# A change to a kernel

A Trainium2 kernel in raw Bass. Each change is traced through the code before it is run; then its result is given, and at the end why.

## The inputs

From the reference program:

~~~python
kernel_name = 'mk_adaln_d1_jaxref_r8_43ea11'
~~~

The reference program's inputs, by name, type and shape:

~~~text
L0_attn_x: float32 [4, 512, 256]
L0_attn_wq: float32 [256, 256]
L0_attn_wk: float32 [256, 64]
L0_attn_wv: float32 [256, 64]
L0_attn_wo: float32 [256, 256]
L0_ffn_gate_w: float32 [16, 256]
L0_ffn_expert_up_w: float32 [16, 352, 256]
L0_ffn_expert_down_w: float32 [16, 256, 176]
L0_ffn_shared_up_w: float32 [704, 256]
L0_ffn_shared_down_w: float32 [256, 352]
L0_c: float32 [4, 256]
L0_wmod: float32 [256, 1536]
~~~

## The kernel

This version passes the check below. Parts that the changes do not touch are left out, as marked.

~~~python
from contextlib import ExitStack
import numpy as np
import concourse.bass as bass
from concourse import mybir
P = 128
ALU = mybir.AluOpType
ACT = mybir.ActivationFunctionType
AX = mybir.AxisListType
F32 = mybir.dt.float32
I32 = mybir.dt.int32
U32 = mybir.dt.uint32
BF16 = mybir.dt.bfloat16
B, T, D = 4, 512, 256
NH, NKV, HD = 32, 8, 8
REP = NH // NKV
DC = D // P
QT = T // P
NT = B * QT
# ... lines 19 to 28 stand in the diff
EPS = 1e-5
NEG = -1e30
REGION = B * T + P
TILES = B * T * TOPK // P + E - 1
ROW = D + 1 + E
DUMMY = E * REGION
ARENA = 40448
SCALE = float(HD) ** -0.5
# ... lines 37 to 43 stand in the diff
    y_sum = [nc.dram_tensor(f"y_sum{i}", (B * T + P, D), F32, kind="Internal").ap() for i in range(2)]
    y_parts = nc.dram_tensor("y_parts", (2, 2, GH, REP, HD, T), F32, kind="Internal").ap()
    with ExitStack() as ctx:
        def sb(name, shape, dt=F32):
            return ctx.enter_context(nc.sbuf_tensor(name, shape, dt))
        def sem(name):
            return ctx.enter_context(nc.semaphore(name))
        bank = ctx.enter_context(nc.psum_tensor("bank", [P, 8, 512], F32))
        ident = sb("ident", [P, P])
        ident_bf = sb("ident_bf", [P, P], BF16)
        mask_qk = sb("mask_qk", [P, REP, P], BF16)
        earlier = sb("earlier", [P, E, E], BF16)
# ... lines 56 to 62 stand in the diff
        mod = sb("mod", [P, 2 * DC, B])
        wo_sb = sb("wo_sb", [P, 2, D])
        ln_st = sb("ln_st", [P, QT, 6])
        ln_mv = sb("ln_mv", [P, QT, 2])
        ln_sd = sb("ln_sd", [P, QT])
        ln_rs = sb("ln_rs", [P, QT])
        arena = sb("arena", [P, ARENA])
        def region(start):
            place = [start]
            def take(*dims, dt=F32):
                n = int(np.prod(dims))
                words = n // 2 if dt == BF16 else n
                piece = arena[:, place[0]:place[0] + words]
                place[0] += words
                assert place[0] <= arena.shape[1]
                if dt != F32:
                    piece = piece.bitcast(dt)
                names = "abcd"[:len(dims)]
                return piece.rearrange(f"p ({' '.join(names)}) -> p {' '.join(names)}", **dict(zip(names, dims)))
            return take
        take = region(0)
# ... lines 84 to 98 left out
        take = region(0)
# ... lines 100 to 107 left out
        gsgn = take(2, D)
        hT = take(DC, T)
# ... lines 110 to 138 stand in the diff
        taken = sb("taken", [P, E])
        slot_f = sb("slot_f", [P, QT, TOPK])
        slots = sb("slots", [P, NT, TOPK], U32)
# ... lines 142 to 149 left out
        def at(t, i):
            if isinstance(i, int):
                return t[i]
# ... lines 153 to 159 stand in the diff
            misc_ready misc_free nm_copy nm_res_done nm_split den_ready rden_ready y_ready prod_ready x2_ready
            lg_done lg_sb lgt_done lg_ready soft exp_l route chain pchain inverted
            p_ready zero_done h2_ready numbered gate_in wu_in wd_in wd_zero ws_in filled sh_up sh_silu sh_a sh_down ys_ready
# ... lines 163 to 176 left out
        def layer_norm(dve, b, to, turned=0):
# ... lines 178 to 185 left out
            dve.wait_ge(s["ln_sdev"], b + 1)
            nc.vector.reciprocal(ln_rs[:, :], ln_sd[:, :]).then_inc(s["soft"], 2)
# ... lines 188 to 196 left out
        q_in = [[sem(f"q_in{h}_{q}") for q in range(QT)] for h in range(2)]
        k_in = [s["k_in0"], s["k_in1"]]
# ... lines 199 to 206 left out
        with nc.Block() as block:
            @block.sync
            def _(sp):
                def load_x(b):
                    sp.dma_start(X[:, b * QT:b * QT + QT, :], x[b].rearrange("(t p) d -> p t d", p=P)).then_inc(x_in[b], 16)
                sp.dma_start(c_sb, c_t.rearrange("(c p) b -> p c b", p=P)).then_inc(s["c_in"], 16)
                load_x(0)
                wm = wmod.rearrange("(c p) n -> p c n", p=P)
                sp.dma_start(wmod_sb[:, :, 0:GA * P], wm[:, :, 0:GA * P]).then_inc(s["wm_in"], 16)
                sp.dma_start(wq_sb, wq.rearrange("(c p) n -> p c n", p=P)).then_inc(s["w_in"], 16)
                sp.dma_start(wk_sb, wk.rearrange("(c p) n -> p c n", p=P)).then_inc(s["w_in"], 16)
                sp.dma_start(wv_sb, wv.rearrange("(c p) n -> p c n", p=P)).then_inc(s["w_in"], 16)
                load_x(1)
                sp.dma_start(wmod_sb[:, :, GA * P:], wm[:, :, GA * P:]).then_inc(s["wg_in"], 16)
# ... lines 221 to 226 stand in the diff
                    for h in range(2):
                        for j in range(PARTS):
                            mine = parts[i][:, h, j, :].unsqueeze(1).to_broadcast([P, PARTS, T])
# ... lines 230 to 233 left out
                    if b == 1:
                        sp.wait_ge(q_out[0], 16 * STORES)
                        sp.wait_ge(s["cleared_q"], 1)
# ... lines 237 to 245 left out
            def _(gp):
                n = [0]
                def step(ins):
                    n[0] += 1
                    ins.then_inc(s["pchain"], 1)
                    gp.wait_ge(s["pchain"], n[0])
# ... lines 252 to 269 left out
                step(nc.gpsimd.affine_select(out=mask_qk[:, :, :], in_=mask_qk[:, :, :], compare_op=ALU.is_ge,
                                             fill=NEG, base=0, pattern=[[0, REP], [-1, P]], channel_multiplier=1))
# ... lines 272 to 276 left out
                step(nc.gpsimd.affine_select(out=before_bf[:, :], in_=before_bf[:, :], compare_op=ALU.is_gt,
                                             fill=0.0, base=0, pattern=[[1, P]], channel_multiplier=-1))
                step(nc.gpsimd.affine_select(out=earlier[:, :, :], in_=earlier[:, :, :], compare_op=ALU.is_gt,
                                             fill=0.0, base=0, pattern=[[1, E], [-1, E]], channel_multiplier=0))
                at_ = 0
# ... lines 282 to 287 left out
            def _(act):
                def deviation(b):
                    act.wait_ge(s["ln_stats"], b + 1)
                    nc.scalar.activation(ln_sd[:, :], ln_mv[:, :, 1], ACT.Sqrt,
                                         bias=eps[:, :]).then_inc(s["ln_sdev"], 1)
# ... lines 293 to 323 left out
            def _(dve):
# ... lines 325 to 343 left out
                nc.vector.tensor_copy(mod[:, SA:SA + DC, :], mod_ps[:, SA:SA + DC, :]).then_inc(s["mod_used"], 1)
                nc.vector.tensor_scalar(mod[:, CA:CA + DC, :], mod_ps[:, CA:CA + DC, :], 1.0, None,
                                        ALU.add).then_inc(s["mod_used"], 1)
                nc.vector.tensor_copy(sc_bc, sc_sb.unsqueeze(3).to_broadcast([P, DC, B, P])).then_inc(s["sc_bcast"], 1)
# ... lines 348 to 360 left out
            def _(pe):
                def turn(b):
                    pe.wait_ge(s["xn_ready"], b + 1)
                    if b > 0:
                        pe.wait_ge(s["h_ready"], DC * b)
                    for c in range(DC):
                        for i in range(QT):
                            last = nc.tensor.transpose(bank[:, c, i * P:i * P + P], xn[:, i, c * P:c * P + P], ident[:, :])
                    last.then_inc(s["tr_done"], 1)
                pe.wait_ge(s["wm_in"], 16)
                pe.wait_ge(s["silu_c"], 1)
                for m in range(2 * DC):
                    for c in range(DC):
                        last = nc.tensor.matmul(bank[:, 7, m * B:m * B + B], wmod_sb[:, c, m * P:m * P + P],
                                                sc_sb[:, c, :], start=(c == 0), stop=(c == DC - 1),
                                                skip_group_check=True)
# ... lines 377 to 380 left out
                for b in range(B):
# ... lines 382 to 392 left out
                    for i in range(QT):
                        for c in range(DC):
                            last = nc.tensor.matmul(bank[:, 5, i * 64:i * 64 + 64], hT[:, c, i * P:i * P + P],
                                                    wv_sb[:, c, :], start=(c == 0), stop=(c == DC - 1),
                                                    skip_group_check=True)
# ... lines 398 to 428 left out
        y_in = [sem("y_in0"), sem("y_in1")]
# ... lines 430 to 434 left out
        def fetch_values(sp, b, h):
# ... lines 436 to 438 left out
            for k in range(2):
                sp.dma_start(Yp[k][:, :], y_parts[h, k].rearrange("g r d t -> (g r d) t")).then_inc(y_in[h], 16)
        def invert(dve, b, h, q):
            dve.wait_ge(y_in[h], 32 * b + 32)
            nc.vector.reciprocal(Yp[1][:, q * P:q * P + P], Yp[1][:, q * P:q * P + P]).then_inc(s["inverted"], 1)
# ... lines 444 to 449 stand in the diff
                def load_kv(b, h):
                    load_k(sp, b, h, K, k_in[h])
                    sp.dma_start(Vc[h][:, :, :, :],
                                 V[:, bass.ds(b * QT, QT), h * GH:h * GH + GH, :]).then_inc(k_in[h], 16)
# ... lines 454 to 503 left out
            def _(pe):
# ... lines 505 to 535 left out
                def weigh_values(b, h, q):
# ... lines 537 to 539 left out
                    for kt in range(q + 1):
                        for g in range(GH):
                            last = nc.tensor.matmul(bank[32 * g:32 * g + 32, OBANK, :], Vc[h][:, kt, g, :],
                                                    pool[:, q % 2, g * QT + kt, :], start=(kt == 0), stop=(kt == q),
                                                    skip_group_check=True)
# ... lines 545 to 591 left out
            def _(act):
                def out_of_psum(b, h, q):
                    m = 4 * (2 * b + h) + q
                    act.wait_ge(s["av_done"], 2 + m + 1)
                    if q == 0:
                        act.wait_ge(y_out[h], 128 * b + 16)
                    nc.scalar.activation(O[h][:, :, q * P:q * P + P],
                                         bank[:, OBANK, :].rearrange("p (r t) -> p r t", r=REP),
                                         ACT.Copy).then_inc(s["o_free"], 1)
                def half(b, h, back=True):
                    u = 2 * b + h
                    for q in range(QT):
                        act.wait_ge(s["av_done"], 4 * u + q + 1)
                        for g in range(GH):
# ... lines 606 to 615 left out
                            elif g == 2 and back:
                                out_of_psum(*prev(b, h), QT - 1)
                half(0, 0, back=False)
                with act.Fori(0, B - 1) as b:
# ... lines 620 to 625 stand in the diff
                def mask(b, h, q, g):
                    unit = E_TOT * (2 * b + h) + E_AT[q, g] + E_UNITS[q] // GH
# ... lines 628 to 632 left out
                def split(b, h, q, use):
# ... lines 634 to 641 left out
                    nc.gpsimd.tensor_tensor(nm_res[:, :], row[:, :], to[:, 0, :], ALU.subtract).then_inc(s["nm_split"], 1)
# ... lines 643 to 646 left out
                    nc.gpsimd.tensor_tensor(to[:, 2, :], nm_res[:, :], to[:, 1, :], ALU.subtract).then_inc(s["nm_split"], 1)
# ... lines 648 to 664 left out
            def _(dve):
# ... lines 666 to 670 left out
                def maxima(b, h, q, g):
                    u = 2 * b + h
                    heads, n = s_banks(q)
                    for k in range(REP // heads):
                        unit = S_TOT * u + S_AT[q, g] + k
                        dve.wait_ge(s["s_ready"], unit + 1)
                        at_ = g * REP + k * heads
# ... lines 678 to 685 left out
                def residual(b, w, use):
# ... lines 687 to 690 left out
                    nc.vector.tensor_tensor(prod[:, :, :], bank[:, MISC, :].rearrange("p (i d) -> p i d", i=2), g1,
                                            ALU.mult).then_inc(s["misc_free"], 1)
                    dve.wait_ge(s["misc_free"], 1 + use + 1)
                    nc.vector.tensor_tensor(xt, xt, prod[:, :, :], ALU.add).then_inc(s["x2_ready"], 1)
# ... lines 695 to 715 left out
                half(0, 0, back=False)
                with dve.Fori(0, B - 1) as b:
# ... lines 718 to 723 stand in the diff
                          ("tile128", TILES), ("partition", 1)):
            PLACE[name] = counts[:, at_:at_ + num]
            at_ += num
        ys_out = [s["ys_out0"], s["ys_out1"]]
        def turn_banks(b):
            return ((0, 1), 2) if b == 0 else ((3, 4), 5) if b == 1 else ((7, 6), 7)
# ... lines 730 to 744 stand in the diff
                sp.dma_start(y_sum[0][NT * P:, :], fill[:, 0:D]).then_inc(s["y_zero"], 16)
# ... lines 746 to 755 stand in the diff
                        with sp.Fori(0, E) as e:
                            row = sp.value_load(pad_row[0:1, bass.ds(e, 1)], min_val=0, max_val=DUMMY - P)
                            sp.dma_start(x_rows[bass.ds(row, P), :], fill[:, :]).then_inc(s["pad_out"], 16)
                    for h in range(2):
                        sp.wait_ge(s["ys_ready"], 2 * n + h + 1)
                        at_ = n * T + 2 * h * P
                        sp.dma_start(y_sum[0][at_:at_ + 2 * P, :].rearrange("(t p) d -> p t d", p=P),
                                     y_shared[:, h]).then_inc(ys_out[h], 16)
            @block.gpsimd
            def _(gp):
                nc.gpsimd.memset(fill[:, :], 0.0).then_inc(s["numbered"], 1)
                gp.wait_ge(s["numbered"], 1)
                nc.gpsimd.tensor_scalar(fill[:, D:D + 1], PLACE["partition"], float(B * T), None,
                                        ALU.add).then_inc(s["filled"], 1)
                nc.gpsimd.tensor_copy(rows[:, :, D], PLACE["token"]).then_inc(s["numbered"], 1)
                nc.gpsimd.tensor_copy(taken[:, :], PLACE["first"]).then_inc(s["numbered"], 1)
                nc.gpsimd.memset(w_down[1], 0.0).then_inc(s["wd_zero"], 1)
                gp.wait_ge(s["numbered"], 3)
                for m in range(B):
                    gp.wait_ge(s["routed"], m + 1)
                    for i in range(QT):
                        for k in range(TOPK):
                            t = m * QT + i
                            gp.indirect_dma_start(x_rows, bass.IndirectOffsetOnAxis(ap=slots[:, t, k:k + 1], axis=0),
                                                  rows[:, t, :], None).then_inc(s["rows_out"], 16)
# ... lines 781 to 795 stand in the diff
                    last.then_inc(s["tr_done"], 1)
                def logits(b):
                    _, k2 = turn_banks(b)
                    pe.wait_ge(s["h_ready"], DC * (B + b) + DC)
                    for i in range(QT):
                        for c in range(DC):
                            t = b * T + i * P
                            last = nc.tensor.matmul(bank[:, k2, i * E:i * E + E], h2T[:, c, t:t + P], gate_sb[:, c, :],
# ... lines 804 to 844 stand in the diff
                    for i in range(1, QT):
                        nc.tensor.matmul(bank[:, 6, i * E:QT * E], ones_bf[:, :], flat[:, 0:(QT - i) * E],
                                         start=False, stop=(i == QT - 1), skip_group_check=True)
                    for i in range(QT):
                        last = nc.tensor.matmul(bank[:, 6, QT * E:QT * E + E], ones_bf[:, :],
                                                flat[:, i * E:i * E + E], start=False, stop=(i == QT - 1),
                                                skip_group_check=True)
                    last.then_inc(s["pos_done"], 1)
                def project_last(w):
                    if w == 0:
                        pe.wait_ge(s["y_ready"], 1 + 2 * B)
                    else:
                        pe.wait_ge(s["pos_used"], 1)
                    for i in range(2):
                        t = (2 * w + i) * P
                        for h in range(2):
# ... lines 861 to 894 stand in the diff
                    for c, k in enumerate((k0, k1)):
                        nc.scalar.activation(h2T[:, c, b * T:b * T + T], bank[:, k, :],
                                             ACT.Copy).then_inc(s["h_ready"], 1)
                    act.wait_ge(s["lg_done"], b + 1)
                    nc.scalar.activation(logit[:, b * QT:b * QT + QT, :],
                                         bank[:, k2, 0:QT * E].rearrange("p (i e) -> p i e", i=QT),
                                         ACT.Copy).then_inc(s["lg_ready"], 1)
# ... lines 902 to 935 stand in the diff
                def step(ins):
                    count[0] += 1
                    ins.then_inc(s["route"], 1)
                    dve.wait_ge(s["route"], count[0])
# ... lines 940 to 943 left out
                def before(v, k, to):
# ... lines 945 to 949 left out
                    step(nc.vector.tensor_tensor(greater, other, mine, ALU.is_gt))
                    step(nc.vector.tensor_tensor(equal, other, mine, ALU.is_equal))
# ... lines 952 to 961 stand in the diff
                    step(nc.vector.tensor_tensor(score, expd, over(inv, E), ALU.mult))
                    by_group = score.rearrange("p t (g e) -> p t g e", g=G)
                    step(nc.vector.tensor_reduce(tmp[:, :, 0:G], by_group, AX.X, ALU.max))
                    before(tmp, G, rank)
                    step(nc.vector.tensor_scalar(tmp[:, :, 0:G], rank[:, :, 0:G], float(TOPG), None, ALU.is_lt))
                    step(nc.vector.tensor_tensor(msk.rearrange("p t (g e) -> p t g e", g=G), by_group,
                                                 tmp[:, :, 0:G].unsqueeze(3).to_broadcast([P, QT, G, E // G]),
                                                 ALU.mult))
                    before(msk, E, rank)
                    if m > 0:
                        dve.wait_ge(s["pos_done"], m)
                    nc.vector.tensor_scalar(sel_bf[:, :, :], rank, float(TOPK), None,
                                            ALU.is_lt).then_inc(s["sel_ready"], 1)
                    step(nc.vector.tensor_scalar(sel, rank, float(TOPK), None, ALU.is_lt))
                    step(nc.vector.tensor_tensor(w, msk, sel, ALU.mult))
                    step(nc.vector.tensor_reduce(kept, w, AX.X, ALU.add))
                    step(nc.vector.tensor_scalar(mx, kept, 1e-20, None, ALU.add))
                    step(nc.vector.reciprocal(inv, mx))
                    step(nc.vector.tensor_tensor(rows[:, m * QT:m * QT + QT, D + 1:ROW], w, over(inv, E), ALU.mult))
                def place(m):
# ... lines 982 to 984 left out
                    nc.vector.tensor_tensor(taken[:, :], taken[:, :], bank[:, 6, QT * E:QT * E + E],
                                            ALU.add).then_inc(s["pos_used"], 1)
                    dve.wait_ge(s["pos_used"], m + 1)
# ... lines 988 to 990 left out
                                                 ALU.is_equal))
                    step(nc.vector.tensor_tensor(big[:, :, :, :], big[:, :, :, :], pos.unsqueeze(2).to_broadcast(wide),
# ... lines 993 to 1019 stand in the diff
                    t = (B - 1) * QT + 2 * w
                    nc.vector.tensor_tensor(prod[:, :, :], bank[:, 7 - w, :].rearrange("p (i d) -> p i d", i=2), g1,
                                            ALU.mult).then_inc(s["added"], 1)
                    dve.wait_ge(s["added"], 2 * w + 1)
# ... lines 1024 to 1037 stand in the diff
                    step(nc.vector.tensor_tensor(n, taken[:, :], PLACE["first"], ALU.subtract))
                    square = [P, E, E]
                    ee = cmp[0][:, 0:E, :]
# ... lines 1041 to 1055 left out
                                                        in1=PLACE["tile128"][0:1], op0=ALU.mult, op1=ALU.add))
                    step(nc.vector.scalar_tensor_tensor(out=tab[:, 1, :], in0=tab[:, 0, :], scalar=float(REGION),
                                                        in1=tab[:, 2, :], op0=ALU.mult, op1=ALU.add))
# ... lines 1059 to 1084 stand in the diff
        scat = [s["scat0"], s["scat1"]]
        back = [sem(f"y_back{b}") for b in range(B)]
        with nc.Block() as block:
# ... lines 1088 to 1094 left out
            def _(sp):
# ... lines 1096 to 1100 left out
                sp.wait_ge(s["rows_out"], 16 * NT * TOPK)
# ... lines 1102 to 1127 left out
            def _(pe):
# ... lines 1129 to 1136 left out
                def up(t, i, e):
                    w = w_up.rearrange("p e c n -> p (e c n)")
                    pe.wait_ge(s["xT_ready"], 2 + t + 1)
                    pe.wait_ge(s["a_ready"], t + 1)
                    for c in range(DC):
                        last = nc.tensor.matmul(bank[:, 2 + i % 2, 0:2 * I], xT[i % 2][:, c, :],
                                                w[:, bass.ds(e * (DC * 2 * I) + c * 2 * I, 2 * I)],
                                                start=(c == 0), stop=(c == DC - 1))
                    last.then_inc(s["up_done"], 1)
# ... lines 1146 to 1151 left out
                def down(t, i, e):
                    pe.wait_ge(s["aT_ready"], 2 + t + 1)
                    pe.wait_ge(s["yo_ready"], t + 1)
                    for c in range(2):
                        w = w_down[c].rearrange("p e n -> p (e n)")
                        last = nc.tensor.matmul(bank[:, 6 + i % 2, 0:D], actT[i % 2][:, c, :],
                                                w[:, bass.ds(e * D, D)], start=(c == 0), stop=(c == 1))
                    last.then_inc(s["dn_done"], 1)
# ... lines 1160 to 1191 left out
            def _(act):
# ... lines 1193 to 1197 left out
                def silu(t, i):
                    act.wait_ge(s["up_done"], 2 + t + 1)
                    act.wait_ge(s["ta_done"], t + 1)
                    nc.scalar.activation(act_g[i % 2], bank[:, 2 + i % 2, 0:I], ACT.Silu).then_inc(s["silu_done"], 1)
# ... lines 1202 to 1220 left out
            def _(dve):
# ... lines 1222 to 1234 left out
                def gated(t, i):
                    dve.wait_ge(s["silu_done"], 2 + t + 1)
                    nc.vector.tensor_tensor(act_g[i % 2], bank[:, 2 + i % 2, I:2 * I], act_g[i % 2],
                                            ALU.mult).then_inc(s["a_ready"], 1)
# ... lines 1239 to 1262 left out
                for b in range(B):
# ... lines 1264 to 1271 left out
                    nc.vector.tensor_tensor(x_b, x_b, y_back[:, b, 0], ALU.add).then_inc(s["fin"], 1)
            @block.gpsimd
            def _(gp):
                def add_rows(t, i, done):
# ... lines 1276 to 1279 left out
                    gp.indirect_dma_start(y_sum[i % 2], bass.IndirectOffsetOnAxis(ap=token_no[i % STEPS][:, :], axis=0),
                                          yo[i % STEPS], None, compute_op=ALU.add).then_inc(scat[i % 2], 16)
                gp.wait_ge(s["y_zero"], 32)
                for h in range(2):
                    gp.wait_ge(ys_out[h], 16 * B)
# ... lines 1285 to 1291 left out
def kernel(L0_attn_x, L0_attn_wq, L0_attn_wk, L0_attn_wv, L0_attn_wo, L0_ffn_gate_w, L0_ffn_expert_up_w,
# ... lines 1293 to 1296 left out
    def cols(w, *dims, order):
        a = np.asarray(w)
        n = a.shape[0]
        return a.reshape(n, *dims).transpose(0, *(1 + i for i in order)).reshape(n, -1)
# ... lines 1301 to 1313 stand in the diff
    args = [nc.dram_tensor(k, v.shape, mybir.dt.from_np(v.dtype), kind="ExternalInput").ap() for k, v in arrays.items()]
    out = nc.dram_tensor("out", (B, T, D), F32, kind="ExternalOutput").ap()
# ... lines 1316 to 1318 left out
~~~

## The check

Each version is built for the chip and then run in the instruction-level simulator with its race detector on. The run must end, and the outputs must be finite and agree with the reference within bounds. A version can fail by a data race, a semaphore race, a deadlock, NaN or inf, wrong values, a read of memory that it has not written, or a refusal by the build. The simulator fills memory that was never written with NaN and refuses most reads of bytes that still belong to an earlier tile.

## Change 1, to the kernel above

~~~diff
--- before.py
+++ after.py
@@ -19,10 +19,9 @@
 GH = NKV // 2
 HH = NH // 2
 E, I = 16, 176
-NE = E + 2
 G, TOPG, TOPK = 4, 2, 4
 I1 = I - P
-LO = 64
+SCHUNKS = (P, P, 2 * I - 2 * P)
 PARTS = 3
 PR = PARTS * PARTS * HD
 KR = 96
@@ -37,7 +36,7 @@
 S_UNITS = [GH * n for n in (1, 2, 4, 4)]
 E_UNITS = [GH * n for n in (1, 1, 2, 2)]
 SA, CA, GA, SB, CB, GB = (DC * n for n in range(6))
-def adaln_block(nc, x, wq, wk, wv, wo, gate_t, up_t, down_t, c_t, wmod, out):
+def adaln_block(nc, x, wq, wk, wv, wo, gate_t, up_t, down_t, shared_up_t, shared_down_t, c_t, wmod, out):
     q_parts = nc.dram_tensor("q_parts", (B, 2, PARTS, PARTS, HD, HH, T), BF16, kind="Internal").ap()
     k_parts = nc.dram_tensor("k_parts", (B, 2, PARTS, PARTS, HD, GH, T), BF16, kind="Internal").ap()
     x_rows = nc.dram_tensor("x_rows", (DUMMY + P, ROW), F32, kind="Internal").ap()
@@ -56,7 +55,6 @@
         before_bf = sb("before_bf", [P, P], BF16)
         ones_bf = sb("ones_bf", [P, P], BF16)
         counts = sb("counts", [P, 3 * E + TOPK + 2 * TILES + 1])
-        counts_i = sb("counts_i", [P, 3 * E + TOPK + 2 * TILES + 1], I32)
         eps = sb("eps", [P, 1])
         X = sb("X", [P, NT, D])
         gate_bc = sb("gate_bc", [P, B, 4, D])
@@ -110,29 +108,33 @@
         res = take(3, T)
         parts = [take(3, PARTS, T, dt=BF16) for i in range(2)]
         xn = take(QT, D)
+        counts_i = take(3 * E + TOPK + 2 * TILES + 1).bitcast(I32)
         take = region(0)
         y_back = take(B, 2, QT, D)
         take = region(0)
         w_up = take(E, DC, 2 * I)
         h2T = take(DC, B * T)
-        gate_sb = take(DC, E)
-        lgT = take(T)
         w_down = [take(E, D) for c in range(2)]
+        ws_up = take(DC, 4 * I)
+        ws_down = take(3, D)
+        fill = take(ROW)
+        take = region(26624)
         rows = take(NT, ROW)
-        fill = take(ROW)
-        ws_up = take(2, DC, 2 * I)
-        ws_down = take(2, 2, D)
         y_shared = take(2, 2, D)
         cmp = [take(TILES + 1, E, dt=BF16) for i in range(2)]
-        sg = [take(2, T) for i in range(2)]
-        tail = region(ARENA - 4096)
-        aT = [tail(2, 2, T) for i in range(2)]
+        sg = [take(T) for k in range(3)]
+        aT = [take(3, T) for i in range(2)]
         tail = region(ARENA - 4096)
         xt = [tail(ROW) for i in range(4)]
         xT = [tail(DC, P) for i in range(2)]
         act_g = [tail(I) for i in range(2)]
         actT = [tail(2, P) for i in range(2)]
         yo = [tail(D) for i in range(4)]
+        gate_sb = sb("gate_sb", [P, DC, E])
+        norm_st = sb("norm_st", [P, NT, 6])
+        norm_mv = sb("norm_mv", [P, NT, 2])
+        norm_sd = sb("norm_sd", [P, NT])
+        norm_rs = sb("norm_rs", [P, NT])
         logit = sb("logit", [P, NT, E])
         rt = sb("rt", [P, 8, QT, E])
         sel_bf = sb("sel_bf", [P, QT, E], BF16)
@@ -153,7 +155,7 @@
             a, *rest = "abcdefgh"[:len(t.shape) - 1]
             rest = " ".join(rest)
             return t[bass.ds(i, 1)].rearrange(f"o {a} {rest} -> (o {a}) {rest}")
-        names = """norm2 y_mm added w_in wm_in wg_in cleared_q c_in wo_in const_done silu_c sc_bcast mod_done mod_used gate_mm gate_used v_ones
+        names = """norm2 y_mm added norm_st norm_mv centred inverse_sd w_in wm_in wg_in cleared_q c_in wo_in const_done silu_c sc_bcast mod_done mod_used gate_mm gate_used v_ones
             ln_stats ln_sdev xn_ready tr_done h_ready qkv_done qkv_high v_done res1 mid_done res2 low_done
             q_out qkv_free
             q_in0 q_in1 k_in0 k_in1 k0_in0 k0_in1 nm_in s_ready s_free st_ready st_free av_done o_free
@@ -221,6 +223,7 @@
                 load_x(2)
                 load_x(3)
                 sp.dma_start(wo_sb[:, :, :], wo.rearrange("(s p) n -> p s n", p=P)).then_inc(s["wo_in"], 16)
+                sp.dma_start(gate_sb[:, :, :], gate_t.rearrange("(c p) e -> p c e", p=P)).then_inc(s["gate_in"], 16)
                 for b in range(B):
                     i = b % 2
                     sp.wait_ge(s["low_done"], b + 1)
@@ -444,6 +447,34 @@
         def normalise(dve, b, h):
             dve.wait_ge(s["inverted"], 4 * (2 * b + h) + 4)
             nc.vector.tensor_tensor(Y[h][:, :], Yp[0][:, :], Yp[1][:, :], ALU.mult).then_inc(s["y_ready"], 1)
+        def norm_start(dve, b0, b1):
+            for t in range(b0 * QT, b1 * QT):
+                last = nc.vector.bn_stats(norm_st[:, t, :], X[:, t, :])
+            last.then_inc(s["norm_st"], 1)
+            dve.wait_ge(s["norm_st"], 1 + (b0 > 0))
+            for t in range(b0 * QT, b1 * QT):
+                last = nc.vector.bn_aggr(norm_mv[:, t, :], norm_st[:, t, :])
+            last.then_inc(s["norm_mv"], 1)
+            dve.wait_ge(s["norm_mv"], 1 + (b0 > 0))
+            for t in range(b0 * QT, b1 * QT):
+                last = nc.vector.scalar_tensor_tensor(out=rows[:, t, 0:D], in0=X[:, t, :], scalar=norm_mv[:, t, 0:1],
+                                                      in1=gate_bc[:, t // QT, 3, :], op0=ALU.subtract, op1=ALU.mult)
+            last.then_inc(s["centred"], 1)
+        def deviation(act, b0, b1):
+            act.wait_ge(s["norm_mv"], 1 + (b0 > 0))
+            nc.scalar.activation(norm_sd[:, b0 * QT:b1 * QT], norm_mv[:, b0 * QT:b1 * QT, 1], ACT.Sqrt,
+                                 bias=eps[:, :]).then_inc(s["ln_sdev"], 1)
+        def norm_end(dve, b0, b1):
+            dve.wait_ge(s["ln_sdev"], B + 1 + (b0 > 0))
+            nc.vector.reciprocal(norm_rs[:, b0 * QT:b1 * QT], norm_sd[:, b0 * QT:b1 * QT]).then_inc(s["inverse_sd"], 1)
+            dve.wait_ge(s["centred"], 1 + (b0 > 0))
+            dve.wait_ge(s["inverse_sd"], 1 + (b0 > 0))
+            for t in range(b0 * QT, b1 * QT):
+                last = nc.vector.scalar_tensor_tensor(out=rows[:, t, 0:D], in0=rows[:, t, 0:D],
+                                                      scalar=norm_rs[:, t:t + 1], in1=gate_bc[:, t // QT, 2, :],
+                                                      op0=ALU.mult, op1=ALU.add)
+                if t % QT == QT - 1:
+                    last.then_inc(s["norm2"], 1)
         with nc.Block() as block:
             @block.sync
             def _(sp):
@@ -620,6 +651,7 @@
                     half(b, 1)
                     half(b + 1, 0)
                 half(B - 1, 1)
+                deviation(act, 0, B - 1)
                 out_of_psum(B - 1, 1, QT - 1)
             @block.gpsimd
             def _(gp):
@@ -718,6 +750,9 @@
                     half(b, 1)
                     half(b + 1, 0)
                 half(B - 1, 1, nxt=False)
+                dve.wait_ge(k_in[1], 32 * B)
+                norm_start(dve, 0, B - 1)
+                norm_end(dve, 0, B - 1)
         PLACE = {}
         at_ = 0
         for name, num in (("first", E), ("k128", E), ("token", NT), ("slot", TOPK), ("tile", TILES),
@@ -730,15 +765,10 @@
         with nc.Block() as block:
             @block.sync
             def _(sp):
-                sp.dma_start(gate_sb, gate_t.rearrange("(c p) e -> p c e", p=P)).then_inc(s["gate_in"], 16)
-                for c in range(2):
-                    sp.dma_start(ws_up[:, :, c, :],
-                                 up_t[E:E + 2, c * P:c * P + P, :].rearrange("e p n -> p e n")).then_inc(s["ws_in"], 16)
+                sp.dma_start(ws_up, shared_up_t.rearrange("(c p) n -> p c n", p=P)).then_inc(s["ws_in"], 16)
                 fetch_values(sp, B - 1, 1)
-                sp.dma_start(ws_down[:, :, 0, :],
-                             down_t[E:E + 2, 0:P, :].rearrange("e p n -> p e n")).then_inc(s["ws_in"], 16)
-                sp.dma_start(ws_down[LO:LO + I1, :, 1, :],
-                             down_t[E:E + 2, P:I, :].rearrange("e p n -> p e n")).then_inc(s["ws_in"], 16)
+                for k, w in enumerate(SCHUNKS):
+                    sp.dma_start(ws_down[0:w, k, :], shared_down_t[k * P:k * P + w, :]).then_inc(s["ws_in"], 16)
                 sp.wait_ge(s["filled"], 1)
                 zeros = fill[:, 0:D].unsqueeze(1).to_broadcast([P, NT + 1, D])
                 sp.dma_start(y_sum[1].rearrange("(t p) d -> p t d", p=P), zeros).then_inc(s["y_zero"], 16)
@@ -746,10 +776,10 @@
                 sp.dma_start(x_rows[DUMMY:, :], fill[:, :]).then_inc(s["pad_out"], 16)
                 for c in range(DC):
                     sp.dma_start(w_up[:, :, c, :],
-                                 up_t[0:E, c * P:c * P + P, :].rearrange("e p n -> p e n")).then_inc(s["wu_in"], 16)
-                sp.dma_start(w_down[0], down_t[0:E, 0:P, :].rearrange("e p n -> p e n")).then_inc(s["wd_in"], 16)
+                                 up_t[:, c * P:c * P + P, :].rearrange("e p n -> p e n")).then_inc(s["wu_in"], 16)
+                sp.dma_start(w_down[0], down_t[:, 0:P, :].rearrange("e p n -> p e n")).then_inc(s["wd_in"], 16)
                 sp.wait_ge(s["wd_zero"], 1)
-                sp.dma_start(w_down[1][0:I1], down_t[0:E, P:I, :].rearrange("e p n -> p e n")).then_inc(s["wd_in"], 16)
+                sp.dma_start(w_down[1][0:I1], down_t[:, P:I, :].rearrange("e p n -> p e n")).then_inc(s["wd_in"], 16)
                 for n in range(B):
                     if n == B - 1:
                         sp.wait_ge(s["run_done"], 1)
@@ -781,15 +811,11 @@
             @block.tensor
             def _(pe):
                 def turn(b):
-                    (k0, k1), k2 = turn_banks(b)
-                    pe.wait_ge(s["norm2"], 4 * b + 4)
+                    (k0, k1), _ = turn_banks(b)
+                    pe.wait_ge(s["norm2"], b + 1)
+                    if b == B - 1:
+                        pe.wait_ge(s["ys_ready"], 2)
                     for c, k in enumerate((k0, k1)):
-                        if b >= 2 and c == 0:
-                            pe.wait_ge(s["ys_ready"], 1) if b == 3 else pe.wait_ge(s["added"], 1)
-                        if b >= 2 and c == 1:
-                            pe.wait_ge(s["pos_used"], b - 1)
-                            if b == 2:
-                                pe.wait_ge(s["added"], 3)
                         for i in range(QT):
                             last = nc.tensor.transpose(bank[:, k, i * P:i * P + P],
                                                        rows[:, b * QT + i, c * P:c * P + P], ident[:, :])
@@ -804,41 +830,38 @@
                                                     start=(i == 0 and c == 0), stop=(c == DC - 1),
                                                     skip_group_check=True)
                     last.then_inc(s["lg_done"], 1)
-                def up(n, j):
-                    v = 2 * n + j
-                    if v >= 2:
-                        pe.wait_ge(s["sh_a"], v - 1)
-                    b0 = 3 * (v % 2)
-                    for k, (c0, w, at_) in enumerate(((0, P, 0), (I, P, 0), (P, I1, 0), (I + P, I1, LO))):
+                def up(n, k):
+                    v = 3 * n + k
+                    if n > 0:
+                        pe.wait_ge(s["sh_a"], v - 2)
+                    w = SCHUNKS[k]
+                    for i in range(2):
+                        c0 = i * 2 * I + k * P
                         for c in range(DC):
-                            last = nc.tensor.matmul(bank[at_:at_ + w, b0 + min(k, 2), :], ws_up[:, j, c, c0:c0 + w],
-                                                    h2T[:, c, n * T:n * T + T], start=(c == 0),
-                                                    stop=(c == DC - 1), skip_group_check=True)
+                            last = nc.tensor.matmul(bank[0:w, 2 * k + i, :], ws_up[:, c, c0:c0 + w],
+                                                    h2T[:, c, n * T:n * T + T], start=(c == 0), stop=(c == DC - 1))
                     last.then_inc(s["sh_up"], 1)
                 def down(n, h):
-                    pe.wait_ge(s["sh_a"], 2 * n + 2)
+                    pe.wait_ge(s["sh_a"], 3 * n + 3)
+                    if n > 0:
+                        pe.wait_ge(s["ys_ready"], 2 * n - 1 + h)
                     if h == 0:
-                        pe.wait_ge(s["lg_ready"], min(n + 3, B))
-                        if n > 0:
-                            pe.wait_ge(s["ys_ready"], 2 * n - 1)
-                    else:
-                        pe.wait_ge(s["pos_used"], n + 1)
-                        pe.wait_ge(s["h_ready"], DC * (B + min(n + 3, B)))
+                        pe.wait_ge(s["lg_ready"], 3 if n == 0 else B)
+                    elif n < B - 1:
+                        pe.wait_ge(s["pos_used"], n + 2)
                     for i in range(2):
                         tok = (2 * h + i) * P
-                        for j in range(2):
-                            nc.tensor.matmul(bank[:, 7 - h, i * D:i * D + D], aT[n % 2][:, j, 0, tok:tok + P],
-                                             ws_down[:, j, 0, :], start=(i == 0 and j == 0), stop=False,
-                                             skip_group_check=True)
-                            last = nc.tensor.matmul(bank[:, 7 - h, i * D:i * D + D],
-                                                    aT[n % 2][LO:LO + I1, j, 1, tok:tok + P],
-                                                    ws_down[LO:LO + I1, j, 1, :], start=False, stop=(j == 1),
+                        for k, w in enumerate(SCHUNKS):
+                            last = nc.tensor.matmul(bank[:, 7 - h, i * D:i * D + D], aT[n % 2][0:w, k, tok:tok + P],
+                                                    ws_down[0:w, k, :], start=(i == 0 and k == 0), stop=(k == 2),
                                                     skip_group_check=True)
                     last.then_inc(s["sh_down"], 1)
                 def positions(m):
                     pe.wait_ge(s["sel_ready"], m + 1)
-                    if m > 0:
-                        pe.wait_ge(s["ys_ready"], 2 * m)
+                    if m == 1:
+                        pe.wait_ge(s["added"], 3)
+                    if m > 1:
+                        pe.wait_ge(s["ys_ready"], 2 * m - 2)
                     flat = sel_bf[:, :, :].rearrange("p t e -> p (t e)")
                     nc.tensor.matmul(bank[:, 6, 0:QT * E], before_bf[:, :], flat, start=True, stop=False,
                                      skip_group_check=True)
@@ -861,34 +884,32 @@
                             last = nc.tensor.matmul(bank[:, 7 - w, i * D:i * D + D], Y[h][:, t:t + P], wo_sb[:, h, :],
                                                     start=(h == 0 and i == 0), stop=(h == 1), skip_group_check=True)
                     last.then_inc(s["y_mm"], 1)
-                turn(0)
                 pe.wait_ge(s["gate_in"], 16)
-                logits(0)
-                turn(1)
-                logits(1)
-                pe.wait_ge(s["ws_in"], 64)
+                for b in range(B - 1):
+                    turn(b)
+                    logits(b)
+                pe.wait_ge(s["ws_in"], 16)
                 for m in range(B):
-                    if m == 0:
-                        pe.wait_ge(s["lg_ready"], 1)
-                    up(m, 0)
-                    positions(m)
-                    if m == 0:
-                        pe.wait_ge(s["lg_ready"], 2)
-                    up(m, 1)
-                    if m == 0:
+                    for k in range(3):
+                        if m == 0:
+                            pe.wait_ge(s["lg_ready"], min(k + 1, 2))
+                        up(m, k)
+                    if m == 1:
+                        pe.wait_ge(s["lg_ready"], 3)
                         project_last(0)
                         project_last(1)
-                    if m + 2 < B:
-                        turn(m + 2)
-                        logits(m + 2)
-                    down(m, 0)
-                    down(m, 1)
+                    if m == 2:
+                        turn(B - 1)
+                        logits(B - 1)
+                    positions(m)
+                    if m > 0:
+                        pe.wait_ge(s["ws_in"], 64)
+                        down(m - 1, 0)
+                        down(m - 1, 1)
+                down(B - 1, 0)
+                down(B - 1, 1)
             @block.scalar
             def _(act):
-                def deviation(b):
-                    act.wait_ge(s["norm2"], 4 * b + 1)
-                    nc.scalar.activation(ln_sd[:, :], ln_mv[:, :, 1], ACT.Sqrt,
-                                         bias=eps[:, :]).then_inc(s["ln_sdev"], 1)
                 def out_of_psum(b):
                     (k0, k1), k2 = turn_banks(b)
                     act.wait_ge(s["tr_done"], B + b + 1)
@@ -902,34 +923,36 @@
                 def exponential(m):
                     act.wait_ge(s["subtracted"], m + 1)
                     nc.scalar.activation(rt[:, 0], rt[:, 0], ACT.Exp).then_inc(s["exp_l"], 1)
-                def silu(v):
+                def silu(n, k):
+                    v = 3 * n + k
                     act.wait_ge(s["sh_up"], v + 1)
-                    if v >= 2:
-                        act.wait_ge(s["sh_a"], v - 1)
-                    b0 = 3 * (v % 2)
-                    nc.scalar.activation(sg[v % 2][:, 0, :], bank[:, b0, :], ACT.Silu).then_inc(s["sh_silu"], 1)
-                    nc.scalar.activation(sg[v % 2][LO:LO + I1, 1, :], bank[0:I1, b0 + 2, :],
+                    if n > 0:
+                        act.wait_ge(s["sh_a"], v - 2)
+                    nc.scalar.activation(sg[k][0:SCHUNKS[k]], bank[0:SCHUNKS[k], 2 * k, :],
                                          ACT.Silu).then_inc(s["sh_silu"], 1)
-                deviation(0)
-                deviation(1)
+                def store(n):
+                    for h in range(2):
+                        act.wait_ge(s["sh_down"], 2 * n + h + 1)
+                        if n > 0:
+                            act.wait_ge(ys_out[h], 16 * n)
+                        nc.scalar.activation(y_shared[:, h], bank[:, 7 - h, :].rearrange("p (t d) -> p t d", t=2),
+                                             ACT.Copy).then_inc(s["ys_ready"], 1)
                 out_of_psum(0)
+                exponential(0)
                 out_of_psum(1)
-                exponential(0)
+                out_of_psum(2)
                 for m in range(B):
-                    silu(2 * m)
-                    if m + 2 < B:
-                        deviation(m + 2)
-                    silu(2 * m + 1)
-                    if m + 2 < B:
-                        out_of_psum(m + 2)
+                    for k in range(3):
+                        silu(m, k)
+                    if m == 2:
+                        out_of_psum(B - 1)
                     if m + 1 < B:
                         exponential(m + 1)
-                    for h in range(2):
-                        act.wait_ge(s["sh_down"], 2 * m + h + 1)
-                        if m > 0:
-                            act.wait_ge(ys_out[h], 16 * m)
-                        nc.scalar.activation(y_shared[:, h], bank[:, 7 - h, :].rearrange("p (t d) -> p t d", t=2),
-                                             ACT.Copy).then_inc(s["ys_ready"], 1)
+                    if m > 0:
+                        store(m - 1)
+                    if m == 1:
+                        deviation(act, B - 1, B)
+                store(B - 1)
             @block.vector
             def _(dve):
                 count = [0]
@@ -952,10 +975,12 @@
                     step(nc.vector.tensor_tensor(equal, equal, tri, ALU.mult))
                     step(nc.vector.tensor_tensor(greater, greater, equal, ALU.add))
                     step(nc.vector.tensor_reduce(to[:, :, 0:k], greater, AX.X, ALU.add))
-                def choose(m):
+                def begin(m):
+                    dve.wait_ge(s["lg_ready"], m + 1)
                     lg = logit[:, m * QT:m * QT + QT, :]
                     step(nc.vector.tensor_reduce(mx, lg, AX.X, ALU.max))
                     nc.vector.tensor_tensor(expd, lg, over(mx, E), ALU.subtract).then_inc(s["subtracted"], 1)
+                def choose(m):
                     dve.wait_ge(s["exp_l"], m + 1)
                     step(nc.vector.tensor_reduce(total, expd, AX.X, ALU.add))
                     step(nc.vector.reciprocal(inv, total))
@@ -993,27 +1018,6 @@
                                                  ALU.mult))
                     step(nc.vector.tensor_reduce(slot_f[:, :, :], big[:, :, :, :], AX.X, ALU.add))
                     nc.vector.tensor_copy(slots[:, m * QT:m * QT + QT, :], slot_f[:, :, :]).then_inc(s["routed"], 1)
-                def norm_and_modulate(b):
-                    for i in range(QT):
-                        last = nc.vector.bn_stats(ln_st[:, i, :], X[:, b * QT + i, :])
-                    step(last)
-                    for i in range(QT):
-                        last = nc.vector.bn_aggr(ln_mv[:, i, :], ln_st[:, i, :])
-                    last.then_inc(s["norm2"], 1)
-                    dve.wait_ge(s["norm2"], 4 * b + 1)
-                    for i in range(QT):
-                        last = nc.vector.scalar_tensor_tensor(out=rows[:, b * QT + i, 0:D], in0=X[:, b * QT + i, :],
-                                                              scalar=ln_mv[:, i, 0:1], in1=gate_bc[:, b, 3, :],
-                                                              op0=ALU.subtract, op1=ALU.mult)
-                    last.then_inc(s["norm2"], 1)
-                    dve.wait_ge(s["ln_sdev"], B + b + 1)
-                    nc.vector.reciprocal(ln_rs[:, :], ln_sd[:, :]).then_inc(s["norm2"], 1)
-                    dve.wait_ge(s["norm2"], 4 * b + 3)
-                    for i in range(QT):
-                        last = nc.vector.scalar_tensor_tensor(out=rows[:, b * QT + i, 0:D], in0=rows[:, b * QT + i, 0:D],
-                                                              scalar=ln_rs[:, i:i + 1], in1=gate_bc[:, b, 2, :],
-                                                              op0=ALU.mult, op1=ALU.add)
-                    last.then_inc(s["norm2"], 1)
                 def last_residual(w):
                     dve.wait_ge(s["y_mm"], w + 1)
                     g1 = gate_bc[:, B - 1, 0, :].unsqueeze(1).to_broadcast([P, 2, D])
@@ -1024,14 +1028,13 @@
                     nc.vector.tensor_tensor(X[:, t:t + 2, :], X[:, t:t + 2, :], prod[:, :, :],
                                             ALU.add).then_inc(s["added"], 1)
                     dve.wait_ge(s["added"], 2 * w + 2)
-                def gated(v):
-                    dve.wait_ge(s["sh_silu"], 2 * v + 2)
-                    n, j, b0 = v // 2, v % 2, 3 * (v % 2)
-                    if n >= 2:
-                        dve.wait_ge(s["sh_down"], 2 * n - 2)
-                    nc.vector.tensor_tensor(aT[n % 2][:, j, 0, :], bank[:, b0 + 1, :], sg[j][:, 0, :], ALU.mult)
-                    nc.vector.tensor_tensor(aT[n % 2][LO:LO + I1, j, 1, :], bank[LO:LO + I1, b0 + 2, :],
-                                            sg[j][LO:LO + I1, 1, :], ALU.mult).then_inc(s["sh_a"], 1)
+                def gated(n):
+                    for k, w in enumerate(SCHUNKS):
+                        dve.wait_ge(s["sh_silu"], 3 * n + k + 1)
+                        if n >= 2:
+                            dve.wait_ge(s["sh_down"], 2 * n - 2)
+                        nc.vector.tensor_tensor(aT[n % 2][0:w, k, :], bank[0:w, 2 * k + 1, :], sg[k][0:w],
+                                                ALU.mult).then_inc(s["sh_a"], 1)
                 def tables():
                     n, tiles, start, end = (few[:, i, :] for i in range(4, 8))
                     nc.vector.tensor_copy(pad_row[:, :], taken[0:1, :]).then_inc(s["run_done"], 1)
@@ -1059,26 +1062,27 @@
                     step(nc.vector.tensor_scalar(tile_row[:, :], tab[:, 1, :], float(DUMMY), None, ALU.min))
                     nc.vector.tensor_scalar(tile_expert[:, :], tab[:, 0, :], float(E - 1), None,
                                             ALU.min).then_inc(s["table"], 1)
-                norm_and_modulate(0)
-                norm_and_modulate(1)
                 dve.wait_ge(s["numbered"], 3)
+                begin(0)
                 for m in range(B):
-                    dve.wait_ge(s["lg_ready"], m + 1)
                     choose(m)
+                    if m == 1:
+                        last_residual(0)
+                        last_residual(1)
                     place(m)
+                    if m + 1 < B:
+                        begin(m + 1)
+                    if m == 0:
+                        dve.wait_ge(y_in[1], 32 * B)
+                    gated(m)
                     if m == 0:
                         for q in range(QT):
                             invert(dve, B - 1, 1, q)
                         normalise(dve, B - 1, 1)
-                    if m + 2 < B:
-                        norm_and_modulate(m + 2)
-                    if m == 0:
-                        last_residual(0)
-                        last_residual(1)
-                    if m == B - 1:
-                        tables()
-                    gated(2 * m)
-                    gated(2 * m + 1)
+                    if m == 1:
+                        norm_start(dve, B - 1, B)
+                        norm_end(dve, B - 1, B)
+                tables()
         STEPS = 4
         TURNS_ = (TILES - 2) // STEPS
         xt_in = [sem(f"xt_in{i}") for i in range(STEPS)]
@@ -1301,13 +1305,11 @@
     a = np.asarray
     wq = cols(L0_attn_wq, 2, HH, HD, order=(0, 2, 1))
     wk = cols(L0_attn_wk, 2, GH, HD, order=(0, 2, 1))
-    sh = a(L0_ffn_shared_up_w).reshape(2, 2, I, D).transpose(1, 0, 2, 3).reshape(2, 2 * I, D)
-    up = np.concatenate([a(L0_ffn_expert_up_w), sh]).transpose(0, 2, 1)
-    sd = a(L0_ffn_shared_down_w).reshape(D, 2, I).transpose(1, 2, 0)
-    down = np.concatenate([a(L0_ffn_expert_down_w).transpose(0, 2, 1), sd])
     arrays = {
         "x": a(L0_attn_x), "wq": wq, "wk": wk, "wv": a(L0_attn_wv), "wo": a(L0_attn_wo),
-        "gate_t": a(L0_ffn_gate_w).T, "up_t": up, "down_t": down, "c_t": a(L0_c).T, "wmod": a(L0_wmod),
+        "gate_t": a(L0_ffn_gate_w).T, "up_t": a(L0_ffn_expert_up_w).transpose(0, 2, 1),
+        "down_t": a(L0_ffn_expert_down_w).transpose(0, 2, 1), "shared_up_t": a(L0_ffn_shared_up_w).T,
+        "shared_down_t": a(L0_ffn_shared_down_w).T, "c_t": a(L0_c).T, "wmod": a(L0_wmod),
     }
     arrays = {k: np.ascontiguousarray(v) for k, v in arrays.items()}
     nc = bacc.Bacc("TRN2", target_bir_lowering=False, num_devices=1)
~~~

### Trace

1. Hunks in diff order.
 - Constants: `NE` and `LO` go; `SCHUNKS` = (128, 128, 96).
 - Signature: `shared_up_t` and `shared_down_t` are added.
 - `counts_i` moves into the arena.
 - Block 3 arena layout is redrawn; `gate_sb` and `norm_*` become own tensors.
 - Semaphores `norm_st norm_mv centred inverse_sd` are added.
 - The `gate_sb` load moves to the first block.
 - New helpers `norm_start`, `deviation`, `norm_end`; batches 0 to 2 are normalised at the end of the attention block.
 - SP: one `ws_up` load and three `ws_down` loads, all on `ws_in`.
 - PE: `turn`, `up`, `down`, `positions` and their order are rewritten (banks 0 to 7).
 - ACT: `silu(n, k)`, `store(n)`, new order.
 - DVE: `begin` split from `choose`; `gated(n)`, new order.
 - Host: shared weights are passed apart from the expert weights.

2. Space. Removed tensor `counts_i`: 3·16+4+2·79+1 = 211 words, 844 bytes. Added: 128+384+128+64+64 = 768 bytes. The total does not grow. Arena, low part: `w_up` 11264, `h2T` to 15360, `w_down` to 23552, `ws_up` to 24960, `ws_down` to 25728, `fill` (273) to 26001, below 26624. From 26624: `rows` to 30992, `y_shared` to 32016, `cmp` to 33296, `sg` to 34832, `aT` to 37904, below 40448. The tail at 36352 (`xt`) overlaps `aT`, but it is used in the next block, as the old `aT` overlap was. Closed.

3. Is `rows` clobbering live attention data? It is now written inside the attention block, after `dve.wait_ge(k_in[1], 32 * B)`. `k_in[1]` gets 32 per batch, 128 after the last `load_kv`, so that wait ends the reads of `V` by those copies. The attention layout is left out, so what lies at 26624 is not visible. No fault can be shown here.

4. Norm counts. `ln_sdev` is B = 4 after the first block. `deviation(act, 0, 3)` makes 5, and `norm_end` waits `B + 1 + 0` = 5; the second makes 6, waited as 6. `norm_mv` 1 then 2, `centred` and `inverse_sd` 1 then 2. `norm2` gets one per batch, 3 then 4; `turn(b)` waits b+1. Same-engine read-after-write in `norm_start` is fenced by `norm_st` and `norm_mv`; `norm_end` waits both `centred` and `inverse_sd`. ACT waits for DVE here before the last `out_of_psum`; the printed DVE tail waits only on `k_in[1]` and on ACT's deviation, so no printed line closes a cycle.

5. Shared weights. The old host code read the up rows as (2, 2, I): gate rows 0 to 351, up rows 352 to 703. The new `c0 = i * 2 * I + k * P` with widths 128, 128, 96 covers 0..351 and 352..703. `ws_down[0:w, k, :]` holds hidden rows k·128 onward, matched by `aT[n % 2][0:w, k, ...]`. The 96-row chunk reads only 96 rows everywhere, so no unwritten rows are read.

6. PSUM, first trips. `turn(0)`/`logits(0)` use banks 0, 1, 2; batch 1 uses 3, 4, 5; batch 2 uses 7, 6, 7. `up(0,0)` writes banks 0 and 1 after `lg_ready` 1; `up(0,1)` banks 2, 3 and `up(0,2)` banks 4, 5 after `lg_ready` 2. `up(1,k)` waits `sh_a` k+1. `project_last(0)` takes bank 7 after `lg_ready` 3, `project_last(1)` bank 6 after `pos_used` 1. `positions(1)` waits `added` 3, which is the read of bank 6 by `last_residual(1)`. `down(0,0)` on bank 7 comes after that, `down(0,1)` after `pos_used` 2.

7. Later trips. m=2: `turn(3)` waits `norm2` 4 and `ys_ready` 2; `positions(2)` waits `ys_ready` 2; `down(1,0)` waits `lg_ready` 4 and `down(1,1)` `pos_used` 3. m=3: `positions(3)` waits `ys_ready` 4; `down(2,1)` waits `pos_used` 4; `down(3,h)` waits `ys_ready` 5 and 6. `sg` reuse is held by `sh_a` v-2, `aT` reuse by `sh_down` 2n-2. Bank reuse closes.

8. Deadlock? ACT: `exponential(0)` needs `begin(0)`, which needs `lg_ready` 1 and `numbered` 3. `project_last` needs `normalise`, which DVE runs after `gated(0)`; PE has issued `up(0,*)` before. `store(0)` follows `exponential(2)`, which needs `begin(2)` after `place(1)`; that needs `positions(1)`, issued before `down(0,*)`. SP's last trip waits `run_done`, given after `gated(3)`, while `store(3)` needs only `ys_out` 48 from trip n=2. No cycle.

9. `aT[0]` at 34832 to 36368 is written by `gated(0)` after `y_in[1]` 128, so after SP's last fetch landed. This fits reuse of an output buffer, though that layout is not shown.

10. `ws_in`. SP issues
 `sp.dma_start(ws_up, ...).then_inc(s["ws_in"], 16)`,
 then `fetch_values(sp, B - 1, 1)`, then three times
 `sp.dma_start(ws_down[0:w, k, :], ...).then_inc(s["ws_in"], 16)`.
 PE does `pe.wait_ge(s["ws_in"], 16)` before `up(0, 0)`, and `pe.wait_ge(s["ws_in"], 64)` before `down`. Is 16 proof that `ws_up` landed? SP never waits on `ws_in` between the loads. Any wait in the omitted lines of `fetch_values` would have to concern the attention output, not this semaphore; nothing printed ties the two. The three later DMAs do not depend on PE having passed 16. So up to four DMAs are in flight on one counter. Of DMA completion semaphores, the Trainium skill (DMA: Bandwidth & Descriptors) states that with two DMAs in flight on one semaphore, a wait for the first one's count can pass on increments of the second, and that completion is not FIFO per issuing engine. It also says the sequencer posts 16 − k at once for a copy on k engines.

11. Could another edge order them? `ws_up` has 128 partitions and the third chunk 96, both splittable over 16 engines, but the same page gives no order between DMAs across engines. The old code waited only for 64, the full sum of its four loads, so it had no such exposure. The other partial-looking count in this block, `ys_out` 16·n, is serialised by `ys_ready` per trip. Here the value 16 can be reached by a mix of `ws_up` and `ws_down` increments, and `up(0,0)` would then read `ws_up` before it is filled. The suspicion stands.

12. Weighing. Counts, banks, arena and slicing close on the printed lines. The step-3 reuse of the arena remains unseen. The one shown fault is the wait for 16 on a semaphore that four unordered DMAs raise; it exists in the program whatever the timing, so a race detector should name it, as a semaphore race ahead of any stale data. The forecast is a semaphore race on `ws_in`.

Verdict before the run: it fails with a semaphore race (chance of passing: 10 in 100).

### Result

The version failed with a semaphore race.

~~~text
SemaphoreRace: PE (I-4695) waits for semaphore $176 ws_in >= 16, which can be met by SP (I-4372) (incremented it to 16) and also by SP (I-4380) (incremented it to 64): on hardware the wait may pass after either.
~~~

## Trying a fix

Step 10 found it: PE's (I-4695) wait for `ws_in >= 16` is meant for the `ws_up` load, but SP's unordered loads, I-4372 (to 16) through I-4380 (to 64), share $176. The `ws_up` load needs its own semaphore, leaving 48 for the three `ws_down` loads.

~~~diff
--- before.py
+++ after.py
@@ -162,5 +162,5 @@
             misc_ready misc_free nm_copy nm_res_done nm_split den_ready rden_ready y_ready prod_ready x2_ready
             lg_done lg_sb lgt_done lg_ready soft exp_l route chain pchain inverted
-            p_ready zero_done h2_ready numbered gate_in wu_in wd_in wd_zero ws_in filled sh_up sh_silu sh_a sh_down ys_ready
+            p_ready zero_done h2_ready numbered gate_in wu_in wd_in wd_zero ws_in ws_up_in filled sh_up sh_silu sh_a sh_down ys_ready
             ys_out0 ys_out1 y_zero subtracted sel_ready pos_done pos_used routed run_done table rows_out pad_out
             cleared tx_done xT_ready up_done silu_done a_ready ta_done aT_ready dn_done yo_ready extra scat0 scat1
@@ -766,5 +766,5 @@
             @block.sync
             def _(sp):
-                sp.dma_start(ws_up, shared_up_t.rearrange("(c p) n -> p c n", p=P)).then_inc(s["ws_in"], 16)
+                sp.dma_start(ws_up, shared_up_t.rearrange("(c p) n -> p c n", p=P)).then_inc(s["ws_up_in"], 16)
                 fetch_values(sp, B - 1, 1)
                 for k, w in enumerate(SCHUNKS):
@@ -889,5 +889,5 @@
                     turn(b)
                     logits(b)
-                pe.wait_ge(s["ws_in"], 16)
+                pe.wait_ge(s["ws_up_in"], 16)
                 for m in range(B):
                     for k in range(3):
@@ -904,5 +904,5 @@
                     positions(m)
                     if m > 0:
-                        pe.wait_ge(s["ws_in"], 64)
+                        pe.wait_ge(s["ws_in"], 48)
                         down(m - 1, 0)
                         down(m - 1, 1)
~~~

`ws_up_in` has one DMA and a wait for its full 16; `ws_in` has three DMAs and a wait for their full 48. PE passes both before its first `down`. One more semaphore should fit, and no other printed wait uses these counts. The remaining risk is a fault that this one hid, chiefly arena reuse or the early normalisation, whose surrounding lines are left out. A pass is the likelier outcome. Chance of passing: 80 in 100.

The patched version passed the check.

The pass confirms that separate counters end the race; the arena reuse and early normalisation, partly behind left-out lines, are checked by it only in the simulator, and the patched version was not run on a chip. The patch cures the fault: each of the two waits now asks for its counter's full total. It gives up one more semaphore and no overlap that the change set out to have. No other printed place needs the same mend.

## Why change 1 failed

The deciding rule is in the Trainium skill's DMA page: a partial count on a semaphore that several DMAs in flight share does not show which DMA's data has landed. Before the change PE waited for all four loads' total ahead of its first `up`. A chip could be harmed: `up(0, 0)` could multiply by weights that have not landed, and that page reports stale data on trn2 from such sharing.

The trace in hindsight. The forecast of the trace was right. Step 10 decided it.

Step 8 is false in "`store(3)` needs only `ys_out` 48": it also waits for `sh_down` 7 and 8. The conclusion survives, as both come from `down(B - 1, h)`.

Step 4 is false in "waits only on `k_in[1]` and on ACT's deviation": the tail also waits on `norm_st`, `norm_mv`, `centred` and `inverse_sd`, all raised by DVE itself.

Steps 3 and 9 lean on layouts left out, and step 3 on `load_k`, whose body is not printed. Step 10 guesses about omitted lines of `fetch_values`. The patched version, with the same arena and order, passed, so the doubts about layouts and counts close for the check only.

To carry over. When a change adds an early wait for part of a DMA semaphore's total, check whether the later loads on that semaphore are ordered after the wait, or after the completion of the loads that the wait counts. If they are ordered after neither, either give the early load its own semaphore, and the remaining wait its new full sum, or add such an order, which costs overlap.
